# A change to a kernel

A Trainium2 kernel in raw Bass for eight cores. Each change is traced through the code before it is run; then its result is given, and at the end why.

## The inputs

From the reference program:

~~~python
kernel_name = 'mk_seq_preln_d1_jaxref_1024_931f25'
def setup_inputs(seed: int = 0):
    np.random.seed(seed)
    _w = jnp.asarray
    def _L0_attn_setup():
        import jax, jax.numpy as jnp
        import numpy as np
        from jax.scipy.linalg import solve_triangular
        B, T, D = (4, 8192, 1024)
        HEAD_DIM = 128
        CHUNK = 64
        key = jax.random.key(seed)
        ks = jax.random.split(key, 8)
        H = D // HEAD_DIM
        x = jax.random.normal(ks[0], (B, T, D), dtype=jnp.float32)
        W_write = jax.random.normal(ks[1], (D, D), dtype=jnp.float32) * 0.02
        W_gate = jax.random.normal(ks[2], (H, D), dtype=jnp.float32) * 0.02
        W_out = jax.random.normal(ks[3], (D, D), dtype=jnp.float32) * 0.02
        W_beta = jax.random.normal(ks[4], (H, D), dtype=jnp.float32) * 0.02
        W_alpha = jax.random.normal(ks[5], (H, D), dtype=jnp.float32) * 0.02
        u = jax.random.uniform(ks[6], (H,), dtype=jnp.float32)
        dt = jnp.exp(u * (jnp.log(jnp.float32(0.1)) - jnp.log(jnp.float32(0.001))) + jnp.log(jnp.float32(0.001)))
        dt_bias = dt + jnp.log(-jnp.expm1(-dt))
        A_log = jnp.log(jax.random.uniform(ks[7], (H,), dtype=jnp.float32, minval=0.001, maxval=16.0))
        return {'x': x, 'W_write': W_write, 'W_gate': W_gate, 'W_out': W_out, 'W_beta': W_beta, 'W_alpha': W_alpha, 'dt_bias': dt_bias, 'A_log': A_log}
    _L0_attn_in = _L0_attn_setup()
    def _L0_ffn_setup():
        import jax, jax.numpy as jnp
        import numpy as np
        NUM_EXPERTS = 4
        key = jax.random.key(seed)
        ks = jax.random.split(key, 8)
        B, L, H = (8, 2048, 1024)
        F = 4 * H
        s = 0.02
        x = jax.random.normal(ks[0], (B, L, H), dtype=jnp.float32)
        Wr = jax.random.normal(ks[1], (H, NUM_EXPERTS), dtype=jnp.float32) * s
        br = jnp.zeros((NUM_EXPERTS,), dtype=jnp.float32)
        We1 = jax.random.normal(ks[2], (NUM_EXPERTS, H, F), dtype=jnp.float32) * s
        be1 = jnp.zeros((NUM_EXPERTS, F), dtype=jnp.float32)
        We2 = jax.random.normal(ks[3], (NUM_EXPERTS, F, H), dtype=jnp.float32) * s
        be2 = jnp.zeros((NUM_EXPERTS, H), dtype=jnp.float32)
        return {'x': x, 'Wr': Wr, 'br': br, 'We1': We1, 'be1': be1, 'We2': We2, 'be2': be2}
    _L0_ffn_in = _L0_ffn_setup()
    _d = {
        "L0_attn_x": _L0_attn_in["x"],
        "L0_attn_W_write": _L0_attn_in["W_write"],
        "L0_attn_W_gate": _L0_attn_in["W_gate"],
        "L0_attn_W_out": _L0_attn_in["W_out"],
        "L0_attn_W_beta": _L0_attn_in["W_beta"],
        "L0_attn_W_alpha": _L0_attn_in["W_alpha"],
        "L0_attn_dt_bias": _L0_attn_in["dt_bias"],
        "L0_attn_A_log": _L0_attn_in["A_log"],
        "L0_ffn_Wr": _L0_ffn_in["Wr"],
        "L0_ffn_br": _L0_ffn_in["br"],
        "L0_ffn_We1": _L0_ffn_in["We1"],
        "L0_ffn_be1": _L0_ffn_in["be1"],
        "L0_ffn_We2": _L0_ffn_in["We2"],
        "L0_ffn_be2": _L0_ffn_in["be2"],
    }
    _x0 = _d["L0_attn_x"]
    _d["L0_attn_x"] = jax.random.normal(jax.random.fold_in(jax.random.key(seed), 1), (8, 2048, 1024), dtype=_x0.dtype)
    del _x0
    return _d
~~~

## The kernel

This version passes the check below. Parts that the changes do not touch are left out, as marked.

~~~python
from contextlib import ExitStack
import numpy as np
import concourse.bass as bass
import concourse.mybir as mybir
from concourse.bass_utils import run_bass_kernel_spmd
F32 = mybir.dt.float32
BF16 = mybir.dt.bfloat16
I32 = mybir.dt.int32
U16 = mybir.dt.uint16
AF = mybir.ActivationFunctionType
ALU = mybir.AluOpType
AX = mybir.AxisListType
D = 1024
H = 8
KC = 8
NE = 4
FG = 8
NT = 19
NSTG = 8
def host_constants():
# ... lines 21 to 30 left out
    cols = np.zeros((128, 4), dtype=np.float32)
# ... lines 32 to 54 left out
def build_nc(T):
    NCH = T // 128
    nc = bass.Bass("TRN2", target_bir_lowering=False)
    dr = {}
    def din(name, shape):
        dr[name] = nc.dram_tensor(name, list(shape), F32, kind="ExternalInput").ap()
# ... lines 61 to 72 left out
    be1_d = nc.dram_tensor("be1_s", [8, 4096], BF16, kind="Internal").ap()
    be2_d = nc.dram_tensor("be2_s", [8, 1024], BF16, kind="Internal").ap()
    with ExitStack() as st:
        def sem(name):
            return st.enter_context(nc.semaphore(name))
        w1 = [st.enter_context(nc.sbuf_tensor("w1_%d" % i, [128, NE * 512], BF16)).ap() for i in range(8)]
        w2 = [st.enter_context(nc.sbuf_tensor("w2_%d" % i, [128, NE * 512], BF16)).ap() for i in range(8)]
        ww, wo = [w[:, 0:1024] for w in w2], [w[:, 1024:2048] for w in w2]
        ABYTES = 147200 - 416
        arena = st.enter_context(nc.sbuf_tensor("arena", [128, ABYTES // 4], F32)).ap()
        views = {F32: arena, BF16: arena.bitcast(BF16), I32: arena.bitcast(I32)}
        size = {F32: 4, BF16: 2, I32: 4}
        pos = [0]
        def take(cols, dt=F32):
            a = pos[0]
            pos[0] = a + (cols * size[dt] + 3) // 4 * 4
            assert pos[0] <= ABYTES, pos[0]
            return views[dt][:, a // size[dt]: a // size[dt] + cols]
        def take3(a, b, dt=F32):
            return take(a * b, dt).rearrange("p (a b) -> p a b", a=a)
        identb = take(128, BF16)
        lg = take3(NCH, 4)
        gidx, sidx, ei = take(NT, I32), take(NT, I32), take(NT, I32)
        pos[0] = 1024
        base = pos[0]
        xsT = take3(KC, NT * 128, BF16)
        h1T = take(NT * 512, BF16).rearrange("p (s f t) -> p s f t", s=NT, f=4)
        h1 = take3(2, 512, BF16)
        oh8 = take3(NT, 128, BF16)
        bes = take(1024, BF16)
        be2s, be1s = bes[0:8], bes[32:40, 0:512]
        b1c = take(2 * 4 * NT).rearrange("p (b f s) -> p b f s", b=2, f=4)
        yacc = take3(NT, 1024)
# ... lines 106 to 113 stand in the diff
        pre = take(2 * (NCH + 1) * 4).rearrange("p (a n e) -> p a n e", a=2, n=NCH + 1)
        cge = take3(4, NCH)
        padt, bast = take(4), take(4)
        slot = take3(NCH, 4)
        slt, slp = take(NCH), take(NCH)
# ... lines 119 to 122 left out
        ide = take3(3, NT)
        eft = take3(3, NT)
        assert pos[0] <= base + 32768
        pos[0] = base
        wg = take3(KC, 24, BF16)
        upto, after, ones = take(128), take(128), take(128)
        mask = take3(2, 128)
        wr = take3(4, 1024)
        br, csum = take(4), take(4)
        bias24, nexpa = take(24), take(8)
        up20 = take(1)
        xb = take3(2, 1024)
# ... lines 135 to 150 left out
        ee = take3(3, 24)
# ... lines 152 to 160 left out
        Pk = take(2 * 1024, BF16).rearrange("p (b h i) -> p b h i", b=2, h=H)
        Qk = take(2 * 1024, BF16).rearrange("p (b h i) -> p b h i", b=2, h=H)
        Rk = take(2 * 1024, BF16).rearrange("p (b h i) -> p b h i", b=2, h=H)
        WT, uu, oT = take3(H, 128, BF16), take3(H, 128, BF16), take3(H, 128, BF16)
        S, Sd = take3(H, 128), take3(H, 128)
        Sb = take(2 * 1024, BF16).rearrange("p (b h i) -> p b h i", b=2, h=H)
        x2 = take(1024)
        x2n = take(1024, BF16)
        junk = take(1024, BF16)
        sb6 = take3(2, 6)
# ... lines 171 to 182 stand in the diff
        emptied = [sem("emptied%d" % i) for i in range(8)]
        unit = {}
        turns = [0] * 8
        step = {"all": 0}
        def place(ring, *name):
            b = step["all"] % 8
            step["all"] += 1
            unit[name] = (b, turns[b])
            turns[b] += 1
            return unit[name]
        def is_full(*name):
            b, j = unit[name]
            return filled[b], j + 1
        def is_out(*name):
# ... lines 197 to 203 stand in the diff
        d_xr, d_x2, d_x2n = sem("d_xr"), sem("d_x2"), sem("d_x2n")
        d_w1, d_w2, d_be1, d_be2 = sem("d_w1"), sem("d_w2"), sem("d_be1"), sem("d_be2")
        d_xg = [sem("d_xg%d" % i) for i in range(NSTG)]
        d_yg, d_rc, d_out = sem("d_yg"), sem("d_rc"), sem("d_out")
        v_set, v_be, v_q9, v_z, v_g, v_dec = (sem("v_set"), sem("v_be"), sem("v_q9"), sem("v_z"),
# ... lines 209 to 215 stand in the diff
                                                 sem("g_sb"), sem("g_xres"))
        g_em, g_qe, g_ken, g_r1, g_kdw, g_sc = (sem("g_em"), sem("g_qe"), sem("g_ken"), sem("g_r1"),
                                                sem("g_kdw"), sem("g_sc"))
# ... lines 219 to 245 stand in the diff
                        e.wait_ge(*is_out("OP", o - 2, 1))
                    e.dma_start(xre[:, o % 2], dr["x"][o * 128:(o + 1) * 128]).then_inc(d_re[o % 2], 16)
                if a < NCH:
# ... lines 249 to 254 stand in the diff
                r = it - 2
                if 0 <= r < NCH:
                    e.wait_ge(v_x2n, r + 1)
                    e.dma_start(x2n_d[r * 128:(r + 1) * 128], x2n).then_inc(d_x2n, 16)
                if 0 <= o < NCH:
# ... lines 260 to 268 stand in the diff
            for g in range(FG):
                if g:
                    e.wait_ge(*is_full("B1", g - 1))
                e.dma_start(be1s, be1_d[:, g * 512:(g + 1) * 512]).then_inc(d_be1, 16)
        def pe_square(e, n, k, g):
# ... lines 274 to 285 left out
            if k <= 6:
                b, j = place("n", "Q", n, k, g)
                e.wait_ge(emptied[b], j)
# ... lines 289 to 292 left out
                m.then_inc(filled[b], 1)
            if k <= 5:
                b, j = place("n", "P", n, k, g)
                e.wait_ge(emptied[b], j)
                for i, h in enumerate(hs):
                    m = e.matmul(pk[b][:, i * 128:(i + 1) * 128], Q(h), P(h), start=True, stop=True)
                m.then_inc(filled[b], 1)
            if k >= 2:
# ... lines 301 to 305 left out
                e.wait_ge(emptied[b], j)
                for i, h in enumerate(hs):
                    m = e.matmul(pk[b][:, i * 128:(i + 1) * 128], Q(h), R(h), start=True, stop=True)
                m.then_inc(filled[b], 1)
        def pe_transposes(e, name, n, src):
            b, j = place("s", name, n)
            e.wait_ge(emptied[b], j)
            for h in range(8):
                m = e.transpose(pkb[b][:, h * 128:(h + 1) * 128], src(h), identb)
            m.then_inc(filled[b], 1)
        def pe_state(e, name, n, g, lhs, rhs, lhs2=None, rhs2=None):
            b, j = place("s", name, n, g)
            e.wait_ge(emptied[b], j)
# ... lines 319 to 323 left out
            m.then_inc(filled[b], 1)
        def pe_wide(e, name, n, half, lhs, w):
            b, j = place("s", name, n, half)
            e.wait_ge(emptied[b], j)
# ... lines 328 to 330 left out
            m.then_inc(filled[b], 1)
        def pe_gram(e, n, hp):
            b, j = place("s", "GA", n, hp)
            e.wait_ge(emptied[b], j)
# ... lines 335 to 338 left out
            m.then_inc(filled[b], 1)
        def prog_tensor(e):
            e.wait_ge(g_set, 1)
            e.wait_ge(d_id, 32)
            for it in range(-2, NCH + 1):
                n, b_, d, a = it, it + 1, it - 1, it + 2
                okn, okb, okd, oka = 0 <= n < NCH, 0 <= b_ < NCH, 0 <= d < NCH, a < NCH
# ... lines 346 to 348 left out
                if okd:
                    e.wait_ge(g_ken, d + 1)
                    e.wait_ge(*is_out("R", d, 7, 0))
                    pe_state(e, "WT", d, 0, lambda h: ken[:, dp, h * 128:(h + 1) * 128], lambda h: Rk[:, 1, h])
                    e.wait_ge(*is_out("R", d, 7, 1))
                    pe_state(e, "WT", d, 1, lambda h: ken[:, dp, h * 128:(h + 1) * 128], lambda h: Rk[:, 1, h])
                if okn:
# ... lines 356 to 362 stand in the diff
                    e.matmul(pk[b][:, 0:8], upto, dcy[:, bp], start=True, stop=True)
                    e.matmul(pk[b][:, 8:16], after, dcy[:, bp], start=True, stop=True)
                    e.matmul(pk[b][:, 16:24], ones, dcy[:, bp], start=True, stop=True).then_inc(filled[b], 1)
                if okn:
                    pe_square(e, n, 2, 0)
                if okd:
                    e.wait_ge(*is_out("WT", d, 0))
# ... lines 370 to 375 left out
                if okd:
                    e.wait_ge(*is_out("WT", d, 1))
# ... lines 378 to 393 left out
                if oka:
                    e.wait_ge(v_xln, a + 1)
# ... lines 396 to 398 left out
                if okb:
                    e.wait_ge(g_dt, b_ + 1)
                    b, j = place("s", "E", b_, 0)
                    e.wait_ge(emptied[b], j)
                    e.matmul(pk[b][:, :], after, dtE[:, 0:4].rearrange("p h i -> p (h i)"),
                             start=True, stop=True).then_inc(filled[b], 1)
# ... lines 405 to 414 left out
                if oka:
# ... lines 416 to 420 left out
                    m.then_inc(filled[b], 1)
# ... lines 422 to 429 left out
                if okd:
                    e.wait_ge(*is_out("OT", d, 0))
                    e.wait_ge(*is_out("OT", d, 1))
                    if d == 0:
                        e.wait_ge(d_wo, 128)
# ... lines 435 to 449 left out
                if oka:
                    if a == 0:
                        e.wait_ge(d_ww, 128)
# ... lines 453 to 458 left out
                    for hp in range(4):
                        e.wait_ge(*is_out("GA", b_, hp))
                    pe_transposes(e, "Q0", b_, lambda h: PA[:, bp, h, 0])
                if okn:
# ... lines 463 to 470 stand in the diff
            e.wait_ge(emptied[b], j)
# ... lines 472 to 477 stand in the diff
            for n in range(NCH):
# ... lines 479 to 494 stand in the diff
                b, j = place("f", "B1", g)
                e.wait_ge(emptied[b], j)
                for f in range(4):
# ... lines 498 to 513 stand in the diff
                        first = len(nc.allocations)
                        x = e.snap(expert[s].val).with_bounds(min_val=0, max_val=512 * (NE - 1))
                        for k in range(KC):
                            m = e.matmul(pk[b][:, :], xsT[:, k, s * 128:(s + 1) * 128],
                                         w1[k][:, bass.ds(x, 512)], start=(k == 0), stop=(k == KC - 1))
                        m.then_inc(filled[b], 1)
                        give_back(e, first, x)
                    if s > 0:
# ... lines 522 to 524 left out
                        e.wait_ge(emptied[b], j)
# ... lines 526 to 528 left out
                        m.then_inc(filled[b], 1)
                e.wait_ge(d_w2, 128 * (g + 1))
                if g == 0:
                    e.wait_ge(d_be2, 16)
                for s in range(NT):
                    e.wait_ge(*is_out("hT", g, s))
                    first = len(nc.allocations)
                    x = e.snap(expert[s].val).with_bounds(min_val=0, max_val=512 * (NE - 1))
                    for half in range(2):
                        hd = slice(half * 512, half * 512 + 512)
                        b, j = place("f", "y", g, s, half)
                        e.wait_ge(emptied[b], j)
# ... lines 541 to 545 left out
                        m.then_inc(filled[b], 1)
                    give_back(e, first, x)
        def act_out(e, dst, src, *name):
            b, j = unit[name]
            e.wait_ge(filled[b], j + 1)
            e.copy(dst, src(b)).then_inc(emptied[b], 1)
        def flat(b):
            return pk[b].rearrange("p (h i) -> p h i", i=128)
        def flatb(b):
            return pkb[b].rearrange("p (h i) -> p h i", i=128)
        def act_square(e, n, k):
            for g in range(2):
                hs = slice(4 * g, 4 * g + 4)
                if k <= 6:
                    act_out(e, Qk[:, k % 2, hs], flat, "Q", n, k, g)
# ... lines 561 to 568 stand in the diff
                r = it - 2
# ... lines 570 to 575 stand in the diff
                    e.drain()
# ... lines 577 to 591 stand in the diff
                    e.drain()
                    e.activation(st2[:, r % 2], l2, AF.Exp, scale=-0.5).then_inc(a_r2, 1)
                if okn:
                    act_square(e, n, 2)
                if okd:
# ... lines 597 to 606 left out
                if okb:
                    b, j = unit["E", b_, 0]
                    e.wait_ge(filled[b], j + 1)
                    e.activation(dtE[:, 0:4], flat(b), AF.Exp).then_inc(emptied[b], 1)
                if okd:
                    act_out(e, oT[:, 4:8], flat, "OT", d, 1)
                if okb:
                    b, j = unit["E", b_, 1]
                    e.wait_ge(filled[b], j + 1)
                    e.activation(dtE[:, 4:8], flat(b), AF.Exp).then_inc(emptied[b], 1)
# ... lines 617 to 623 left out
                if oka:
                    e.wait_ge(v_g, a + 1)
                    e.activation(gb[:, a % 2, 0:8], nsp[:, a % 2, 0:8], AF.Exp)
                    e.activation(gb[:, a % 2, 8:16], nsp[:, a % 2, 8:16], AF.Exp, scale=0.5).then_inc(a_gb, 1)
                if okn:
                    act_square(e, n, 6)
                if okb:
# ... lines 631 to 640 stand in the diff
        def dve_norm(v, a):
            x = xb[:, a % 2]
            v.wait_ge(d_x[a % 2], 16 * (a // 2 + 1))
# ... lines 644 to 662 left out
            v.tensor_scalar(q[:, 0:8], q[:, 0:8], r2, 1e-24, ALU.mult, ALU.max).then_inc(v_q9, 1)
        def dve_xln(v, a):
            m, s = mv[:, a % 2], sta[:, a]
            v.wait_ge(a_rn, a + 1)
            v.tensor_scalar(xr[:, a % 2, 0:1024], xb[:, a % 2], m[:, 0:1], s[:, 0:1],
                            ALU.subtract, ALU.mult).then_inc(v_xln, 1)
            v.tensor_scalar(s[:, 1:2], s[:, 0:1], 1.0, None, ALU.add)
            v.tensor_scalar(s[:, 2:3], m[:, 0:1], s[:, 0:1], -1.0, ALU.mult, ALU.mult).then_inc(v_sta, 1)
        def dve_r(v, n, k):
            for g in range(2):
                hs = slice(4 * g, 4 * g + 4)
                b, j = unit["R", n, k, g]
                v.wait_ge(filled[b], j + 1)
                prev = R1[:, hs] if k == 2 else Rk[:, (k - 1) % 2, hs]
                v.tensor_tensor(Rk[:, k % 2, hs], flat(b), prev, ALU.add).then_inc(emptied[b], 1)
        def dve_out(v, dst, src, *name):
            b, j = unit[name]
            v.wait_ge(filled[b], j + 1)
            v.tensor_copy(dst, src(b)).then_inc(emptied[b], 1)
        def dve_gram(v, n, hp):
            b, j = unit["GA", n, hp]
            v.wait_ge(filled[b], j + 1)
            hs = slice(2 * hp, 2 * hp + 2)
            v.tensor_tensor(PA[:, n % 2, hs].rearrange("p h a i -> p (h a i)"), pk[b],
                            EM[:, hs].rearrange("p h a i -> p (h a i)"), ALU.mult).then_inc(emptied[b], 1)
        def dve_x2(v, d, half):
            b, j = unit["OP", d, half]
            v.wait_ge(filled[b], j + 1)
            hd = slice(half * 512, half * 512 + 512)
            v.tensor_tensor(x2[:, hd], pk[b], xre[:, d % 2, hd], ALU.add).then_inc(emptied[b], 1)
        def dve_v(v, a, half):
            b, j = unit["V", a, half]
            v.wait_ge(filled[b], j + 1)
            v.tensor_tensor(vt[:, a % 3, half * 512:(half + 1) * 512].rearrange("p (h i) -> p h i", i=128), flat(b),
                            col(gb[:, a % 2, 8 + 4 * half:12 + 4 * half]), ALU.mult).then_inc(emptied[b], 1)
        def dve_ln2(v, d):
# ... lines 699 to 703 left out
            v.tensor_scalar(q2, mv[:, 2 + d % 2, 1:2], 1e-5, None, ALU.add).then_inc(v_ln2, 1)
# ... lines 705 to 707 left out
        def dve_x2n(v, r):
            m, q = mv[:, 2 + r % 2], st2[:, r % 2]
            v.wait_ge(a_r2, r + 1)
            if r:
                v.wait_ge(d_x2n, 16 * r)
            v.tensor_scalar(x2n, x2, m[:, 0:1], q, ALU.subtract, ALU.mult).then_inc(v_x2n, 1)
        def dve_logits(v, r):
# ... lines 715 to 717 left out
            v.scalar_tensor_tensor(lg[:, r, 1:4], lgr[:, 5:8], q, br[:, 1:4], ALU.mult, ALU.subtract).then_inc(v_rt, 1)
        def dve_router_set(v):
            v.wait_ge(d_wr, 16)
# ... lines 721 to 745 stand in the diff
                if okn:
                    dve_r(v, n, 2)
                if oka:
# ... lines 749 to 753 left out
                if okd:
                    for g in range(2):
# ... lines 756 to 758 left out
                        v.wait_ge(filled[b], j + 1)
                        v.tensor_tensor(S[:, 4 * g:4 * g + 4], flat(b), Sd[:, 4 * g:4 * g + 4],
                                        ALU.add).then_inc(emptied[b], 1)
# ... lines 762 to 765 left out
                if okr:
                    dve_x2n(v, r)
                    dve_logits(v, r)
# ... lines 769 to 774 stand in the diff
                    v.scalar_tensor_tensor(ex[:, a % 2], w, -1.0, w, ALU.mult, ALU.max).then_inc(v_z, 1)
                if okn:
                    dve_r(v, n, 5)
                if okb:
                    dve_out(v, KQ[:, :, 0], flatb, "K", b_)
                    dve_out(v, KQ[:, :, 1], flatb, "QT", b_)
                if oka:
# ... lines 782 to 785 left out
                    v.scalar_tensor_tensor(nsp[:, a % 2, 16:24], w[:, 16:24], 0.0, lnu[:, a % 2, 16:24],
                                           ALU.max, ALU.add).then_inc(v_dec, 1)
                if okd:
                    v.wait_ge(g_xres, d + 1)
                    if d:
                        v.wait_ge(d_x2, 16 * d)
# ... lines 792 to 816 left out
            for g in range(FG):
                b, j = unit["B1", g]
                v.wait_ge(filled[b], j + 1)
                v.tensor_copy(b1c[:, g % 2].rearrange("p f s -> p (f s)"), pk[b][:, 0:4 * NT]).then_inc(emptied[b], 1)
                v.drain()
                for s in range(NT):
                    b, j = unit["hT", g, s]
                    v.wait_ge(filled[b], j + 1)
# ... lines 825 to 827 left out
                    m.then_inc(emptied[b], 1)
                if g == 0:
                    v.wait_ge(d_yg, 16 * NT)
                for s in range(NT):
                    for half in range(2):
                        b, j = unit["y", g, s, half]
                        hd = slice(half * 512, half * 512 + 512)
# ... lines 835 to 847 stand in the diff
            v.drain()
            e0, e1, e2, e3 = eq[:, :, 0], eq[:, :, 1], eq[:, :, 2], eq[:, :, 3]
            v.tensor_copy(ohf[:, :, 0], e0)
            v.tensor_tensor(ohf[:, :, 1], e1, e0, ALU.is_gt)
# ... lines 852 to 858 left out
            v.tensor_copy(ohb, ohf).then_inc(v_oh, 1)
            b, j = unit["RK", 0]
            v.memset(pre[:, 0, 0:1], 0.0)
            v.wait_ge(filled[b], j + 1)
# ... lines 863 to 885 left out
            v.tensor_tensor(ide[:, 0], eft[:, 0], eft[:, 1], ALU.add)
            v.drain()
            v.tensor_tensor(ide[:, 0], ide[:, 0], eft[:, 2], ALU.add)
            v.tensor_scalar(padt, bast, 128.0, None, ALU.mult)
# ... lines 890 to 897 stand in the diff
            v.tensor_tensor(slot, slot, padt[:, None].broadcast_to([128, NCH, 4]), ALU.add)
            v.drain()
            v.tensor_mul(slot, slot, ohf)
# ... lines 901 to 916 left out
            v.tensor_tensor(ohp, col(slp), iota[:, None].broadcast_to([128, NCH, 128]),
                            ALU.is_equal).then_inc(v_op, 1)
            b, j = unit["ID", 0]
# ... lines 920 to 934 stand in the diff
        def pool_w1(e, g):
            for k in range(KC):
# ... lines 937 to 957 stand in the diff
                okn, okb, okd = 0 <= n < NCH, 0 <= b_ < NCH, 0 <= d < NCH
                bp = b_ % 2
                if it == 1:
                    pool_w1(e, 0)
                if okb:
                    e.wait_ge(v_dec, b_ + 1)
                    e.tensor_mul(dcy[:, bp], nsp[:, bp, 16:24], nexpa).then_inc(g_dec, 1)
                if okd:
                    e.wait_ge(g_sb, d) if d else None
                    e.tensor_tensor(Sd, S, col(ee[:, d % 3, 16:24]), ALU.mult).then_inc(g_sd, 1)
                if okb:
                    e.wait_ge(g_dec, b_ + 1)
                    if b_:
# ... lines 971 to 976 stand in the diff
                    x, xs = xr[:, bp], xsh[:, bp]
                    rn, rs = x[:, 1024:1040].bitcast(F32), xs[:, 1024:1040].bitcast(F32)
                    e.tensor_mul(s[:, 0:8], gb[:, bp, 8:16], rs)
# ... lines 980 to 983 left out
                    e.tensor_mul(s[:, 32:40], s[:, 0:8], ee[:, b_ % 3, 8:16]).then_inc(g_sc, 1)
# ... lines 985 to 987 left out
                if okd:
                    e.wait_ge(*is_out("B", d, 0))
                    e.wait_ge(*is_out("B", d, 1))
                    e.tensor_copy(Sb[:, d % 2], S).then_inc(g_sb, 1)
                    e.wait_ge(d_re[d % 2], 16 * (d // 2 + 1))
                    e.wait_ge(v_sta, d + 1)
                    e.tensor_scalar(xre[:, d % 2], xre[:, d % 2], sta[:, d, 1:2], sta[:, d, 2:3],
                                    ALU.mult, ALU.add).then_inc(g_xres, 1)
                if okb:
                    e.wait_ge(*is_out("E", b_, 0))
                    e.wait_ge(*is_out("E", b_, 1))
                    e.tensor_tensor(EM, dtE[:, :, None].broadcast_to([128, H, 2, 128]),
                                    mask[:, None].broadcast_to([128, H, 2, 128]), ALU.mult).then_inc(g_em, 1)
                    pool_by_head(e, qe, x[:, 0:1024], s[:, 16:24]).then_inc(g_qe, 1)
                    pool_by_head(e, ken[:, bp], xs[:, 0:1024], s[:, 24:32]).then_inc(g_ken, 1)
                    for hp in range(4):
                        e.wait_ge(*is_out("GA", b_, hp))
                    e.tensor_tensor(R1, PA[:, bp, :, 0], identb[:, None].broadcast_to([128, H, 128]),
# ... lines 1006 to 1019 stand in the diff
                e.indirect_dma_start(out=yacc[:, s], out_offset=None, in_=x2_d[:],
                                     in_offset=bass.IndirectOffsetOnAxis(ap=gidx[:, s:s + 1], axis=0),
                                     bounds_check=last, oob_is_err=False).then_inc(d_yg, 16)
            for g in range(1, FG):
# ... lines 1024 to 1030 stand in the diff
                e.indirect_dma_start(out=out_d[:], out_offset=bass.IndirectOffsetOnAxis(ap=sidx[:, s:s + 1], axis=0),
                                     in_=yacc[:, s], in_offset=None,
                                     bounds_check=last, oob_is_err=False).then_inc(d_out, 16)
            e.wait_ge(d_out, 16 * NT)
# ... lines 1035 to 1062 left out
~~~

## The check

Each version is built for the chip and then run in the instruction-level simulator with its race detector on. The run must end, and the outputs must be finite and agree with the reference within bounds. A version can fail by a data race, a semaphore race, a deadlock, NaN or inf, wrong values, a read of memory that it has not written, or a refusal by the build. The simulator fills memory that was never written with NaN and refuses most reads of bytes that still belong to an earlier tile. The race detector takes semaphore waits and drains, with what follows from them, as order. Queue order serves between TensorE's matmuls and transposes, except in the row-tile case below; on another engine it does not order a compute instruction's write after an earlier compute instruction's read, whatever the distance. It also counts as data races, when nothing orders them, two engines on one PSUM bank and 32-partition quadrant, reads included; two matmuls from different row tiles of one tiling mode into one bank and quadrant; and two Pool instructions in which different Q7 cores both read or both write the same 16 partitions, the cores being counted from each operand's start partition. A wait on an engine's compute instruction covers its earlier compute instructions. Most reads of SBUF or PSUM bytes last written under another tensor's name are refused, padding included.

## Change 1, to the kernel above

~~~diff
--- before.py
+++ after.py
@@ -106,8 +106,6 @@
         stage = yacc.rearrange("p s d -> p (s d)").bitcast(BF16)[:, 30 * 1024: 38 * 1024].rearrange(
             "p (s d) -> p s d", s=NSTG)
         pos[0] = base
-        beforeb, onesb = take(128, BF16), take(128, BF16)
-        iota, cols = take(128), take(4)
         mx, eq = take(NCH), take3(NCH, 4)
         ohf, ohb = take3(NCH, 4), take3(NCH, 4, BF16)
         anyp = take3(2, NCH)
@@ -171,12 +169,10 @@
         q2, l2 = take(1), take(1)
         st2 = take3(2, 1)
         lgr = take(8)
-        pos[0] = base
-        be1f, be2f, beh, bel = None, None, None, None
-        bb = Pk.rearrange("p b h i -> p (b h i)")
-        be_f = bb.bitcast(F32)[:, 0:160]
-        be_h = bb[:, 512:672]
-        be_l = bb[:, 1024:1184]
+        iota, cols = take(128), take(4)
+        beforeb, onesb = take(128, BF16), take(128, BF16)
+        be_f = take(160)
+        be_h, be_l = take(160, BF16), take(160, BF16)
         pk = [st.enter_context(nc.psum_tensor("bank%d" % i, [128, 512], F32)).ap() for i in range(8)]
         pkb = [p.bitcast(BF16) for p in pk]
         filled = [sem("filled%d" % i) for i in range(8)]
@@ -197,7 +193,7 @@
             b, j = unit[name]
             return emptied[b], j + 1
         d_c, d_bl, d_bs, d_z = sem("d_c"), sem("d_bl"), sem("d_bs"), sem("d_z")
-        d_id, d_ww, d_wo, d_wr = sem("d_id"), sem("d_ww"), sem("d_wo"), sem("d_wr")
+        d_up, d_id, d_ww, d_wo, d_wr = sem("d_up"), sem("d_id"), sem("d_ww"), sem("d_wo"), sem("d_wr")
         d_x = [sem("d_x0"), sem("d_x1")]
         d_re = [sem("d_re0"), sem("d_re1")]
         d_sh = [sem("d_sh0"), sem("d_sh1")]
@@ -209,7 +205,7 @@
                                               sem("v_g"), sem("v_dec"))
         v_xln, v_sta, v_x2n = sem("v_xln"), sem("v_sta"), sem("v_x2n")
         v_ln2, v_rt = sem("v_ln2"), sem("v_rt")
-        v_oh, v_op, v_idx = sem("v_oh"), sem("v_op"), sem("v_idx")
+        v_oh, v_ei, v_op, v_idx, v_oh8 = sem("v_oh"), sem("v_ei"), sem("v_op"), sem("v_idx"), sem("v_oh8")
         a_set, a_rn, a_ln, a_gb, a_r2 = sem("a_set"), sem("a_rn"), sem("a_ln"), sem("a_gb"), sem("a_r2")
         a_ee = sem("a_ee")
         g_set, g_dec, g_sd, g_dt, g_kq, g_sb, g_xres = (sem("g_set"), sem("g_dec"), sem("g_sd"), sem("g_dt"), sem("g_kq"),
@@ -219,27 +215,24 @@
         def col(t, n=128):
             return t[:, :, None].broadcast_to([t.shape[0], t.shape[1], n])
         def prog_sync(e):
-            e.dma_start(be_f[:, 0:128], dr["be1"]).then_inc(d_bl, 16)
-            e.dma_start(be_f[:, 128:160], dr["be2"]).then_inc(d_bl, 16)
             e.dma_start(xb[:, 0], dr["x"][0:128]).then_inc(d_x[0], 16)
-            for t, n in ((upto, "c_upto"), (after, "c_after"), (ones, "c_ones"),
-                         (mask.rearrange("p a i -> p (a i)"), "c_mask"), (br, "brR"),
-                         (bias24, "bias24"), (nexpa, "alg"), (up20, "c_up20")):
+            e.dma_start(up20, dr["c_up20"]).then_inc(d_up, 16)
+            for t, n in ((bias24, "bias24"), (nexpa, "alg"), (upto, "c_upto"), (after, "c_after"), (ones, "c_ones"),
+                         (mask.rearrange("p a i -> p (a i)"), "c_mask"), (br, "brR")):
                 e.dma_start(t, dr[n]).then_inc(d_c, 16)
-            e.dma_start(wr.rearrange("p e d -> p (e d)"), dr["wrR"]).then_inc(d_wr, 16)
-            e.wait_ge(v_be, 1)
-            e.dma_start(be1_d[0:4].rearrange("r (a c) -> (r a) c", c=128), be_h[:, 0:128]).then_inc(d_bs, 16)
-            e.dma_start(be1_d[4:8].rearrange("r (a c) -> (r a) c", c=128), be_l[:, 0:128]).then_inc(d_bs, 16)
-            e.dma_start(be2_d[0:4].rearrange("r (a c) -> (r a) c", c=32), be_h[:, 128:160]).then_inc(d_bs, 16)
-            e.dma_start(be2_d[4:8].rearrange("r (a c) -> (r a) c", c=32), be_l[:, 128:160]).then_inc(d_bs, 16)
+            e.dma_start(xb[:, 1], dr["x"][128:256]).then_inc(d_x[1], 16)
             e.wait_ge(g_set, 1)
             e.dma_start(xr_d[0:1], Sb.rearrange("p b h i -> p (b h i)")[0:1, 0:1040].bitcast(U16)).then_inc(d_z, 16)
-            e.wait_ge(d_z, 16)
             for it in range(-2, NCH + 2):
                 a, o, c = it + 2, it - 1, it + 3
-                if c < NCH:
-                    if c >= 2:
-                        e.wait_ge(v_xln, c - 1)
+                if it == 0:
+                    e.dma_start(wr.rearrange("p e d -> p (e d)"), dr["wrR"]).then_inc(d_wr, 16)
+                    e.dma_start(be_f[:, 0:128], dr["be1"]).then_inc(d_bl, 16)
+                    e.dma_start(be_f[:, 128:160], dr["be2"]).then_inc(d_bl, 16)
+                    e.dma_start(iota, dr["c_iota"]).then_inc(d_rc, 16)
+                    e.dma_start(cols, dr["c_cols"]).then_inc(d_rc, 16)
+                if 2 <= c < NCH:
+                    e.wait_ge(v_xln, c - 1)
                     e.dma_start(xb[:, c % 2], dr["x"][c * 128:(c + 1) * 128]).then_inc(d_x[c % 2], 16)
                 if 0 <= o < NCH:
                     if o >= 2:
@@ -249,6 +242,8 @@
                     e.wait_ge(v_xln, a + 1)
                     e.dma_start(xr_d[a * 128 + 1:a * 128 + 129], xr[:, a % 2].bitcast(U16)).then_inc(d_xr, 16)
                     e.wait_ge(d_xr, 16 * (a + 1))
+                    if a == 0:
+                        e.wait_ge(d_z, 16)
                     if a >= 2:
                         e.wait_ge(g_kdw, a - 1)
                     e.dma_start(xsh[:, a % 2].bitcast(U16), xr_d[a * 128:(a + 1) * 128]).then_inc(d_sh[a % 2], 16)
@@ -260,9 +255,11 @@
                     e.wait_ge(*is_out("OP", o, 0))
                     e.wait_ge(*is_out("OP", o, 1))
                     e.dma_start(x2_d[o * 128:(o + 1) * 128], x2).then_inc(d_x2, 16)
-            e.wait_ge(v_rt, NCH)
-            e.dma_start(iota, dr["c_iota"]).then_inc(d_rc, 16)
-            e.dma_start(cols, dr["c_cols"]).then_inc(d_rc, 16)
+            e.wait_ge(v_be, 1)
+            e.dma_start(be1_d[0:4].rearrange("r (a c) -> (r a) c", c=128), be_h[:, 0:128]).then_inc(d_bs, 16)
+            e.dma_start(be1_d[4:8].rearrange("r (a c) -> (r a) c", c=128), be_l[:, 0:128]).then_inc(d_bs, 16)
+            e.dma_start(be2_d[0:4].rearrange("r (a c) -> (r a) c", c=32), be_h[:, 128:160]).then_inc(d_bs, 16)
+            e.dma_start(be2_d[4:8].rearrange("r (a c) -> (r a) c", c=32), be_l[:, 128:160]).then_inc(d_bs, 16)
             e.wait_ge(v_idx, 1)
             e.wait_ge(d_bs, 64)
             e.dma_start(be2s, be2_d[:]).then_inc(d_be2, 16)
@@ -356,7 +353,7 @@
                     pe_square(e, n, 1, 1)
                 if okb:
                     if b_ == 0:
-                        e.wait_ge(d_c, 16 * 8)
+                        e.wait_ge(d_c, 16 * 7)
                     e.wait_ge(g_dec, b_ + 1)
                     b, j = place("s", "DS", b_)
                     e.wait_ge(emptied[b], j)
@@ -463,8 +460,8 @@
                     pe_square(e, n, 7, 1)
                 if oka:
                     pe_wide(e, "V", a, 1, lambda k: xT[:, k], ww)
-            pe_route(e)
-            pe_ffn(e)
+            expert = pe_route(e)
+            pe_ffn(e, expert)
         def pe_route(e):
             e.wait_ge(v_oh, 1)
             b, j = place("s", "RK", 0)
@@ -472,6 +469,12 @@
             e.matmul(pk[b][:, 0:64], beforeb, ohb.rearrange("p n e -> p (n e)"), start=True, stop=True)
             e.matmul(pk[b][:, 64:128], onesb, ohb.rearrange("p n e -> p (n e)"),
                      start=True, stop=True).then_inc(filled[b], 1)
+            e.wait_ge(v_ei, 1)
+            expert = []
+            for s in range(NT):
+                first = len(nc.allocations)
+                expert.append(e.value_load(ei[0:1, s:s + 1]))
+                give_back(e, first + 1, expert[0])
             e.wait_ge(v_op, 1)
             b, j = place("s", "ID", 0)
             e.wait_ge(emptied[b], j)
@@ -479,16 +482,19 @@
                 m = e.matmul(pk[b][:, 0:57], ohp[:, n], rhs57[:, n].rearrange("p c s -> p (c s)"),
                              start=(n == 0), stop=(n == NCH - 1))
             m.then_inc(filled[b], 1)
+            return expert
         def give_back(e, first, value):
             for a in list(nc.allocations)[first:]:
                 e.free_register(type(value.val)(a.name, value.val.engine))
-        def pe_ffn(e):
-            e.wait_ge(v_idx, 1)
-            expert = []
-            for s in range(NT):
-                first = len(nc.allocations)
-                expert.append(e.value_load(ei[0:1, s:s + 1]))
-                give_back(e, first + 1, expert[0])
+        def pe_gathered(e, s):
+            e.wait_ge(d_xg[s % NSTG], 16 * (s // NSTG + 1))
+            b, j = place("f", "xs", s)
+            e.wait_ge(emptied[b], j)
+            for k in range(KC):
+                m = e.transpose(pkb[b][:, k * 128:(k + 1) * 128], stage[:, s % NSTG, k * 128:(k + 1) * 128], identb)
+            m.then_inc(filled[b], 1)
+        def pe_ffn(e, expert):
+            e.wait_ge(v_oh8, 1)
             for g in range(FG):
                 e.wait_ge(d_w1, 128 * (g + 1))
                 e.wait_ge(d_be1, 16 * (g + 1))
@@ -498,16 +504,13 @@
                     m = e.matmul(pk[b][:, f * NT:(f + 1) * NT], be1s[:, f * 128:(f + 1) * 128], oh8[32:40, :, 0],
                                  start=True, stop=True)
                 m.then_inc(filled[b], 1)
+                if g == 0:
+                    pe_gathered(e, 0)
                 for s in range(NT + 1):
                     if s < NT:
                         if g == 0:
-                            e.wait_ge(d_xg[s % NSTG], 16 * (s // NSTG + 1))
-                            b, j = place("f", "xs", s)
-                            e.wait_ge(emptied[b], j)
-                            for k in range(KC):
-                                m = e.transpose(pkb[b][:, k * 128:(k + 1) * 128],
-                                                stage[:, s % NSTG, k * 128:(k + 1) * 128], identb)
-                            m.then_inc(filled[b], 1)
+                            if s + 1 < NT:
+                                pe_gathered(e, s + 1)
                             e.wait_ge(*is_out("xs", s))
                         b, j = place("f", "h1", g, s)
                         e.wait_ge(emptied[b], j)
@@ -561,8 +564,7 @@
                 if k <= 5:
                     act_out(e, Pk[:, k % 2, hs], flat, "P", n, k, g)
         def prog_scalar(e):
-            e.wait_ge(d_c, 16 * 8)
-            e.activation(nexpa, nexpa, AF.Exp).then_inc(a_set, 1)
+            e.wait_ge(d_up, 16)
             for it in range(-2, NCH + 2):
                 n, b_, d, a = it, it + 1, it - 1, it + 2
                 okn, okb, okd, oka = 0 <= n < NCH, 0 <= b_ < NCH, 0 <= d < NCH, a < NCH
@@ -570,6 +572,15 @@
                 okr = 0 <= r < NCH
                 if okn:
                     act_square(e, n, 1)
+                if okd:
+                    for g in range(2):
+                        b, j = unit["WT", d, g]
+                        e.wait_ge(filled[b], j + 1)
+                        e.mul(WT[:, 4 * g:4 * g + 4], flat(b), -1.0).then_inc(emptied[b], 1)
+                if okb:
+                    b, j = unit["DS", b_]
+                    e.wait_ge(filled[b], j + 1)
+                    e.activation(ee[:, b_ % 3], pk[b][:, 0:24], AF.Exp).then_inc(emptied[b], 1)
                 if oka:
                     e.wait_ge(v_q9, a + 1)
                     e.activation(l9[:, a % 2], q9[:, a % 2], AF.Ln, scale=float(2.0 ** 40))
@@ -577,15 +588,9 @@
                     e.activation(sta[:, a, 0:1], l9[:, a % 2, 8:9], AF.Exp, scale=-0.5, bias=up20)
                     e.activation(xr[:, a % 2, 1024:1040].bitcast(F32), l9[:, a % 2, 0:8], AF.Exp, scale=-0.5,
                                  bias=up20).then_inc(a_rn, 1)
-                if okd:
-                    for g in range(2):
-                        b, j = unit["WT", d, g]
-                        e.wait_ge(filled[b], j + 1)
-                        e.mul(WT[:, 4 * g:4 * g + 4], flat(b), -1.0).then_inc(emptied[b], 1)
-                if okb:
-                    b, j = unit["DS", b_]
-                    e.wait_ge(filled[b], j + 1)
-                    e.activation(ee[:, b_ % 3], pk[b][:, 0:24], AF.Exp).then_inc(emptied[b], 1)
+                if it == -2:
+                    e.wait_ge(d_c, 16 * 7)
+                    e.activation(nexpa, nexpa, AF.Exp).then_inc(a_set, 1)
                 if okr:
                     e.wait_ge(v_ln2, r + 1)
                     e.activation(l2, q2, AF.Ln)
@@ -631,10 +636,11 @@
                     act_out(e, qeT[:, b_ % 2], flatb, "QE", b_)
                     act_out(e, Q0, flatb, "Q0", b_)
             e.wait_ge(v_idx, 1)
+            act_out(e, xsT[:, :, 0:128], flatb, "xs", 0)
             for g in range(FG):
                 for s in range(NT):
-                    if g == 0:
-                        act_out(e, xsT[:, :, s * 128:(s + 1) * 128], flatb, "xs", s)
+                    if g == 0 and s + 1 < NT:
+                        act_out(e, xsT[:, :, (s + 1) * 128:(s + 2) * 128], flatb, "xs", s + 1)
                     b, j = unit["h1", g, s]
                     e.wait_ge(filled[b], j + 1)
                     e.copy(h1[:, s % 2], pk[b]).then_inc(emptied[b], 1)
@@ -721,25 +727,23 @@
             v.tensor_tensor(wr[:, 1:4], wr[:, 1:4], wr[:, 0:1].broadcast_to([128, 3, 1024]), ALU.subtract)
             v.tensor_tensor(br[:, 1:4], br[:, 1:4], br[:, 0:1].broadcast_to([128, 3]), ALU.subtract)
             v.memset(lg, 0.0)
-            v.drain()
-            v.tensor_reduce(csum[:, 1:4], wr[:, 1:4], AX.X, ALU.add)
-            v.drain()
-        def prog_vector(v):
             v.wait_ge(d_bl, 32)
             v.tensor_copy(be_h, be_f)
-            v.drain()
+            v.wait_ge(d_rc, 32)
+            v.tensor_scalar(beforeb, iota, cols[:, 0:1], None, ALU.is_gt)
+            v.memset(onesb, 1.0)
+            v.drain()
+            v.tensor_reduce(csum[:, 1:4], wr[:, 1:4], AX.X, ALU.add)
             v.tensor_tensor(be_l, be_f, be_h, ALU.subtract).then_inc(v_be, 1)
+            v.drain()
+        def prog_vector(v):
             dve_norm(v, 0)
-            v.wait_ge(d_c, 16 * 8)
-            v.wait_ge(a_set, 1)
-            v.tensor_scalar(nexpa, nexpa, -1.0, None, ALU.mult)
-            v.wait_ge(g_set, 1)
             for it in range(-2, NCH + 2):
                 n, b_, d, a = it, it + 1, it - 1, it + 2
                 okn, okb, okd, oka = 0 <= n < NCH, 0 <= b_ < NCH, 0 <= d < NCH, a < NCH
                 r = it - 2
                 okr = 0 <= r < NCH
-                if it == 0:
+                if it == 1:
                     dve_router_set(v)
                 if okr:
                     dve_dot(v, r, 1)
@@ -769,6 +773,10 @@
                 if oka:
                     b, j = unit["G", a]
                     w = w32[:, a % 2]
+                    if a == 0:
+                        v.wait_ge(d_c, 16 * 7)
+                        v.wait_ge(a_set, 1)
+                        v.tensor_scalar(nexpa, nexpa, -1.0, None, ALU.mult)
                     v.wait_ge(filled[b], j + 1)
                     v.tensor_tensor(w, pk[b][:, 0:24], bias24, ALU.add).then_inc(emptied[b], 1)
                     v.drain()
@@ -835,13 +843,8 @@
                         v.wait_ge(filled[b], j + 1)
                         v.tensor_tensor(yacc[:, s, hd], pk[b], yacc[:, s, hd], ALU.add).then_inc(emptied[b], 1)
         def dve_route(v):
-            v.wait_ge(d_x2, 16 * NCH)
-            v.wait_ge(d_x2n, 16 * NCH)
-            v.wait_ge(d_rc, 32)
             v.wait_ge(g_sb, NCH)
             v.drain()
-            v.tensor_scalar(beforeb, iota, cols[:, 0:1], None, ALU.is_gt)
-            v.memset(onesb, 1.0)
             v.tensor_reduce(mx, lg, AX.X, ALU.min)
             v.drain()
             v.tensor_tensor(eq, lg, col(mx, 4), ALU.is_le)
@@ -890,8 +893,7 @@
             v.drain()
             v.tensor_scalar(ide[:, 1], ide[:, 0], 512.0, None, ALU.mult)
             v.drain()
-            v.tensor_copy(ei, ide[:, 1])
-            v.tensor_scalar(oh8[0:40], col(ide[0:40, 0]), cols[0:40, 1:2], None, ALU.is_equal)
+            v.tensor_copy(ei, ide[:, 1]).then_inc(v_ei, 1)
             v.tensor_tensor(slot, pk[b][:, 0:64].rearrange("p (n e) -> p n e", e=4), pre[:, cur, 0:NCH],
                             ALU.add).then_inc(emptied[b], 1)
             v.drain()
@@ -920,15 +922,14 @@
             v.wait_ge(filled[b], j + 1)
             v.tensor_copy(eft.rearrange("p a s -> p (a s)"), pk[b][:, 0:57]).then_inc(emptied[b], 1)
             v.drain()
-            v.scalar_tensor_tensor(ide[:, 0], eft[:, 2], 128.0, eft[:, 1], ALU.mult, ALU.add)
-            v.tensor_scalar(ide[:, 1], eft[:, 0], -4096.0, 4096.0, ALU.mult, ALU.add)
-            v.drain()
-            v.tensor_add(ide[:, 2], ide[:, 0], ide[:, 1])
-            v.tensor_copy(gidx, ide[:, 0])
-            v.drain()
-            v.tensor_copy(sidx, ide[:, 2])
-            v.drain()
-            v.nop().then_inc(v_idx, 1)
+            v.scalar_tensor_tensor(ide[:, 1], eft[:, 2], 128.0, eft[:, 1], ALU.mult, ALU.add)
+            v.tensor_scalar(ide[:, 2], eft[:, 0], -4096.0, 4096.0, ALU.mult, ALU.add)
+            v.drain()
+            v.tensor_copy(gidx, ide[:, 1]).then_inc(v_idx, 1)
+            v.tensor_scalar(oh8[0:40], col(ide[0:40, 0]), cols[0:40, 1:2], None, ALU.is_equal).then_inc(v_oh8, 1)
+            v.tensor_add(ide[:, 2], ide[:, 1], ide[:, 2])
+            v.drain()
+            v.tensor_copy(sidx, ide[:, 2]).then_inc(v_oh8, 1)
         def pool_by_head(e, dst, src, s):
             return e.tensor_tensor(dst.rearrange("p (h i) -> p h i", i=128) if len(dst.shape) == 2 else dst,
                                    src.rearrange("p (h i) -> p h i", i=128), col(s), ALU.mult)
@@ -937,21 +938,18 @@
                 e.dma_start(w1[k].rearrange("p (e f) -> p e f", e=NE),
                             dr["we1"].rearrange("e r f -> r e f")
                             [k * 128:(k + 1) * 128, :, g * 512:(g + 1) * 512]).then_inc(d_w1, 16)
-        def pool_w2(e, g):
-            for i in range(8):
-                r, c = (4 * g + i // 2) * 128, i % 2 * 512
-                e.dma_start(w2[i].rearrange("p (e d) -> p e d", e=NE),
-                            dr["we2"].rearrange("e r d -> r e d")[r:r + 128, :, c:c + 512]).then_inc(d_w2, 16)
+        def pool_w2(e, g, i):
+            r, c = (4 * g + i // 2) * 128, i % 2 * 512
+            e.dma_start(w2[i].rearrange("p (e d) -> p e d", e=NE),
+                        dr["we2"].rearrange("e r d -> r e d")[r:r + 128, :, c:c + 512]).then_inc(d_w2, 16)
         def prog_gpsimd(e):
+            e.memset(S, 0.0)
+            e.memset(Sb.rearrange("p b h i -> p (b h i)"), 0.0).then_inc(g_set, 1)
             e.dma_start(identb, dr["c_ident"]).then_inc(d_id, 16)
             e.dma_start(wg, dr["wgbaT"].rearrange("(k p) c -> p k c", p=128)).then_inc(d_id, 16)
             for k in range(KC):
                 e.dma_start(ww[k], dr["wwT"][k * 128:(k + 1) * 128]).then_inc(d_ww, 16)
-            for k in range(KC):
-                e.dma_start(wo[k], dr["woT"][k * 128:(k + 1) * 128]).then_inc(d_wo, 16)
-            e.memset(S, 0.0)
-            e.memset(Sb.rearrange("p b h i -> p (b h i)"), 0.0).then_inc(g_set, 1)
-            e.wait_ge(d_c, 16 * 8)
+            e.wait_ge(d_c, 16 * 7)
             e.wait_ge(d_id, 32)
             for it in range(-2, NCH + 1):
                 n, b_, d, a = it, it + 1, it - 1, it + 2
@@ -971,6 +969,9 @@
                         e.wait_ge(g_em, b_)
                     e.tensor_tensor(dtE, upto[:, None].broadcast_to([128, H, 128]), col(dcy[:, bp]),
                                     ALU.mult).then_inc(g_dt, 1)
+                    if b_ == 0:
+                        for k in range(KC):
+                            e.dma_start(wo[k], dr["woT"][k * 128:(k + 1) * 128]).then_inc(d_wo, 16)
                     e.wait_ge(*is_out("DS", b_))
                     e.wait_ge(d_sh[bp], 16 * (b_ // 2 + 1))
                     s = scl[:, bp]
@@ -1006,14 +1007,17 @@
                                     ALU.add).then_inc(g_r1, 1)
                     pool_by_head(e, kdw[:, bp], xs[:, 0:1024], s[:, 32:40]).then_inc(g_kdw, 1)
             last = e.to_reg(T - 1)
+            e.wait_ge(d_x2n, 16 * NCH)
             e.wait_ge(v_idx, 1)
-            pool_w2(e, 0)
             for s in range(NT):
                 if s >= NSTG:
                     e.wait_ge(*is_full("xs", s - NSTG))
                 e.indirect_dma_start(out=stage[:, s % NSTG], out_offset=None, in_=x2n_d[:],
                                      in_offset=bass.IndirectOffsetOnAxis(ap=gidx[:, s:s + 1], axis=0),
                                      bounds_check=last, oob_is_err=False).then_inc(d_xg[s % NSTG], 16)
+                if 8 <= s < 16:
+                    pool_w2(e, 0, s - 8)
+            e.wait_ge(d_x2, 16 * NCH)
             for s in range(NT):
                 if s == 15:
                     e.wait_ge(*is_full("xs", NT - 1))
@@ -1024,7 +1028,9 @@
                 e.wait_ge(*is_full("h1", g - 1, NT - 1))
                 pool_w1(e, g)
                 e.wait_ge(*is_full("y", g - 1, NT - 1, 1))
-                pool_w2(e, g)
+                for i in range(8):
+                    pool_w2(e, g, i)
+            e.wait_ge(v_oh8, 2)
             for s in range(NT):
                 e.wait_ge(*is_out("y", FG - 1, s, 0))
                 e.wait_ge(*is_out("y", FG - 1, s, 1))
~~~

### Trace

1. The hunks, in the diff's order.
- `beforeb, onesb, iota, cols` leave the route scratch at `base`. They go to the end of the first-phase layout, after `lgr`, with own buffers `be_f, be_h, be_l` (before, views of `Pk`).
- New semaphores `d_up, v_ei, v_oh8`.
- SP: `up20` on `d_up`, `d_c` down to seven loads, `xb[:, 1]` early. `wr`, `be_f`, `iota`, `cols` load at `it == 0`; the `be1_d`/`be2_d` stores follow the loop.
- TensorE: `ei` loads move into `pe_route` after `v_ei`; `pe_gathered` runs one tile ahead; `pe_ffn` waits for `v_oh8`.
- ScalarE: `WT` and `DS` before the norm, `nexpa` at `it == -2`, `xs` one tile ahead.
- VectorE: router setup at `it == 1` also makes `be_h, be_l, beforeb, onesb`. `dve_route` drops its DMA waits, and `v_idx` now fires at `gidx`, ahead of `oh8` and `sidx`.
- Pool: memsets first, `wo` later, `w2` spread through the gathers, waits on `d_x2n`, `d_x2`, `v_oh8`.

2. Counts of the setup loads. The `d_c` list is `bias24, nexpa, upto, after, ones, mask, br`: seven, and every wait is `16 * 7`. `up20` has `d_up`, which ScalarE awaits before its first use as `bias=up20`. `d_x[0]` gets x blocks 0, 2, ... and `d_x[1]` 1, 3, ...; the loop skips c = 1 through `2 <= c`. No block is loaded twice.

3. Does `nexpa` deadlock? ScalarE does its Exp after `a_rn` at it = -2. VectorE waits for `a_set` only in the `oka` part for a = 0, after its `v_xln`, which needs `a_rn` alone. Pool reads `nexpa` after `v_dec`, which follows the multiply by -1. This closes.

4. Zero row and state. Pool memsets `Sb`, then `g_set`; SP stores the zero row and waits for `d_z` before the first `xsh` load. Pool's first overwrite of `Sb` comes after its `d_sh` wait, which SP reaches past `d_z`. Closed.

5. Router setup. At it = 0 SP issues `wr`, `be_f`, `iota`, `cols`. VectorE at it = 1 waits for `d_bl` at 32 and `d_rc` at 32 (two loads each). `be_l` reads `be_h` after a drain. `beforeb` and `onesb` precede `ohb`'s `v_oh`, for which TensorE waits. Every new name is written before its read.

6. Expert registers. `ei` is copied from `ide[:, 1]` with `v_ei`, and TensorE waits for 1. `ide[:, 1]` is rewritten only after several drains, and `ide[:, 0]` now survives for `oh8`. Closed.

7. Run-ahead of the gathers. Banks go B1, xs0, xs1, h1(0), xs2, h1(1), hT(0), xs3. ScalarE copies xs0, then xs1 and h1(0), in that same order. Pool's gather s = 8 waits for xs0 full, so `stage` slot 0 has been read. Pool's `w2` loads sit between gathers 8 and 15, and TensorE needs `d_w2` only after all h1 tiles. No cycle appears.

8. Where does the tail of the first phase lie against `stage`? The second-phase layout can be added up: base 1024; `xsT` 38912 to 39936; `h1T` 19456 to 59392; `h1` 2048 to 61440; `oh8` 4864 to 66304; `bes` 2048 to 68352; `b1c` 608 to 68960; `yacc` 77824 to 146784, exactly `ABYTES`. `stage` begins at 30·2048 = 61440 bytes into `yacc`, so it spans 130400 to 146784.

9. The end E of the first phase. The visible takes are: start to `xb`, 28708; `ee` 288; `Pk` through `Sb` 30720; `x2` to `lgr` 8288; the new tail 512 + 16 + 256 + 256 + 640 + 320 + 320 = 2320. That makes 70324. Lines 135-150 and 152-160 are left out, but the used shapes of their names bound them, aliases aside:
- `xr` and `xsh` 8320, `xre` 8192, `vt` 6144, `xT` 2048;
- `KQ` 4096, `PA` 8192, `EM` at least 4096, `dtE` 4096;
- `qe` 2048, `qeT` 4096, `Q0` 2048, `ken` 4096, `kdw` 4096, `R1` 2048.

This sums to 63616, so E is about 133940 plus small statistics, and it cannot exceed 146784. `cols` starts at E - 1808, near 132132 or higher, and `be_h, be_l` start at E - 640, near 133300 or higher. On that count both lie inside `stage`.

10. Who reads those bytes late? First, `be_h` and `be_l`: SP's stores `e.dma_start(be1_d[0:4]..., be_h[:, 0:128]).then_inc(d_bs, 16)` and three more now come after the whole loop. Pool's path to `stage` is `e.wait_ge(d_x2n, 16 * NCH)`, `e.wait_ge(v_idx, 1)`, then gathers for s = 0..7 with no further wait. Is there an indirect order? `v_idx` comes from VectorE, and no printed line there waits for `d_bs`. `d_x2n` counts the x2n stores only, issued before the be stores. The wait `e.wait_ge(d_bs, 64)` is on SP and guards `be2s` and `be1s`; it reaches TensorE through `d_be1`, thus gathers from s = 8 on, but not the first eight. The Trainium skill's DMA page says that nothing orders DMAs across the 16 engines except the completion semaphore. The store's read of `be_h` and the gather's write of `stage` are unordered.

11. Second, `cols`: `v.tensor_copy(gidx, ide[:, 1]).then_inc(v_idx, 1)` is followed by `v.tensor_scalar(oh8[0:40], ..., cols[0:40, 1:2], ...)`. A wait on `v_idx` covers the copy and what precedes it, not this later read. The first eight gathers cover all of `stage`, so the read of `cols` can meet a gather's write. The old order had `oh8` before `v_idx`; here nothing holds Pool back. `iota`, `beforeb` and `onesb` escape, since their last reads precede `v_idx`.

12. Other early writes. `x2` ends at E - 6512; its last store is counted by `d_x2`, awaited only before the `yacc` gathers. It meets `stage` only if E exceeds 136912, which depends on left-out lines. The add into `ide[:, 2]` and the `sidx` copy run after the first `v_oh8` increment while ScalarE may write xs0 to xs3 into `xsT`. Whether `ide` lies in those bytes depends on lines 119-122. Neither is needed for the finding.

13. Weighing. Waits and counts elsewhere close. The unordered pairs of steps 10 and 11 follow from the printed waits; their overlap rests on the size bound of step 9, which aliases in left-out lines could loosen by a few KiB. For these pairs the detector counts only waits and drains, with what follows from them, so favourable timing would not excuse them. The forecast is a data race between the first `stage` gathers and the late readers of the moved tail: the `be_h`/`be_l` stores and the `oh8` read of `cols`.

Verdict before the run: it fails with a data race (chance of passing: 14 in 100).

### Result

The version failed with a data race.

~~~text
RaceCondition: Single-core race (core 0)
WRITE(arena) without proper synchronization with prior op READ(arena) which is DVE instruction #975, but this WRITE is only synchronized with DVE instructions through #974. The current op is SDMA packets on SWDGE queue 0 (qPoolDynamic) engines 0,1,2,3,4,5,6,7,8,9,10,11,12,13,14,15 (#31 on engine 0).
Prior Instruction I-19690 : DVE TensorScalarPtr out=[dt.bfloat16@arena_set+30720:[[73392, 40], [1, 2432]]] in=[dt.float32@arena_set+2584:[[36696, 40], [1, 19], [0, 128]], dt.float32@arena_set+35591:[[36696, 40], [1, 1]]] op0=AluOpType.is_equal reverse0=False op1=AluOpType.bypass reverse1=False apply_transpose=False is_tensor_scalar_addr=False is_scalar_tensor_tensor=False is_tensor_tensor_scan=False negate_second_output=False  update:S[v_oh8]++1
Current Instruction I-17650 :  PL DMACopy out=[dt.bfloat16@arena_set+70320:[[73392, 128], [1, 1024]]] in=[dt.bfloat16@x2n_s_set:[[1024, 2048], [1, 1024]], dt.int32@arena_set+133:[[36696, 128], [1, 1]], R[Pool_val_2047_17641]] queue=qPoolDynamic mode=Copy oob_is_err=False cce_op=AluOpType.bypass single_packet=False ant_dge_precooked=False  update:S[d_xg5]+=16
~~~

## Trying a fix

Step 11: DVE #975 reads `cols` at 35591·4 = 142364; the `d_xg5` gather writes `stage` slot 5, bytes 140640 to 142688. So E = 144168: step 10's `be_h`/`be_l` and step 12's `x2` (133560 to 137656) overlap too. Pool must wait for all three readers.

~~~diff
--- before.py
+++ after.py
@@ -1009,5 +1009,7 @@
             last = e.to_reg(T - 1)
             e.wait_ge(d_x2n, 16 * NCH)
-            e.wait_ge(v_idx, 1)
+            e.wait_ge(d_x2, 16 * NCH)
+            e.wait_ge(d_bs, 64)
+            e.wait_ge(v_oh8, 1)
             for s in range(NT):
                 if s >= NSTG:
@@ -1018,5 +1020,4 @@
                 if 8 <= s < 16:
                     pool_w2(e, 0, s - 8)
-            e.wait_ge(d_x2, 16 * NCH)
             for s in range(NT):
                 if s == 15:
~~~

The `v_oh8` wait covers the `cols` read and everything before it, `v_idx` included; `d_x2` and `d_bs` cover the stores' reads. None of these counts needs a gather, so no cycle arises, and the second `v_oh8` increment follows the first through a drain. `ide` at 10336 meets only xs tiles 17 and 18, written after later VectorE releases. No space changes. The remaining risk is a fault in left-out lines that the first race hid. Chance of passing: 83 in 100.

The patched version passed the check.

The run confirms that the patched version, not run on a chip, passes; none of the three waits was tested alone. The patch cures the reported fault but adds more order than needed. "Pool must wait for all three readers" is false for `x2`: its last store precedes the last x2n store in the same rings, which `d_x2n` counts. Forming `oh8` before the `gidx` copy would also order the `cols` read, but the `be_h`/`be_l` stores would still need `d_bs`; that form was not run.

## Why change 1 failed

The rule comes from the check: a wait on an engine's compute instruction covers that instruction and its earlier compute instructions, not the next. Before the change `oh8` preceded `v_idx`, and `cols` lay 1024 bytes past `base`, outside `stage`.

Nothing printed orders the reported pair on a chip either, but the read is VectorE's next instruction and five gathers go out first, so actual harm is unclear and was not run.

The trace in hindsight. The forecast was right, and step 11 decided it. Step 9's "E is about 133940 plus small statistics" is false: E is 10228 bytes higher. The conclusion survives, since that was a lower estimate resting on left-out lines.

Step 10's race was not run in isolation; its bytes, 143528 to 144168, do lie in slot 6 of `stage`, and the patched version orders them through `d_bs`.

Step 12's doubts: E exceeds 136912, so `x2` does overlap `stage`. Its last store comes before the last x2n store on SP's queue, and within one ring a later packet's write comes after an earlier packet's read, so the wait on `d_x2n` already covered it. `ide` lies in tiles 17 and 18 of `xsT`, not 0 to 3.

To carry over. When a signal is moved earlier or scratch is relocated, list every read, a DMA's included, that the waits before the released DMAs do not cover, and check in bytes whether the buffers that those DMAs write overlap what it reads.
